# A change to a kernel

A Trainium2 kernel in Tile for eight cores. Each change is traced through the code before it is run; then its result is given, and at the end why.

## The inputs

From the reference program:

~~~python
kernel_name = 'mk_hybrid_d1_jaxref_r4_c8ff23'
~~~

The reference program's inputs, by name, type and shape, before any split over the cores:

~~~text
L0_attn_a_x: bfloat16 [2, 2048, 512]
L0_attn_a_conv_w: bfloat16 [3, 512, 384]
L0_attn_a_conv_b: bfloat16 [384]
L0_attn_a_wq: bfloat16 [128, 8, 64]
L0_attn_a_bq: bfloat16 [8, 64]
L0_attn_a_wk: bfloat16 [128, 8, 64]
L0_attn_a_bk: bfloat16 [8, 64]
L0_attn_a_wv: bfloat16 [128, 8, 64]
L0_attn_a_bv: bfloat16 [8, 64]
L0_attn_a_wo: bfloat16 [8, 64, 128]
L0_attn_a_bo: bfloat16 [128]
L0_attn_a_proj_w: bfloat16 [128, 512]
L0_attn_a_proj_b: bfloat16 [512]
L0_attn_b_Wq: bfloat16 [512, 512]
L0_attn_b_Wk: bfloat16 [512, 512]
L0_attn_b_Wv: bfloat16 [512, 512]
L0_attn_b_Wo: bfloat16 [512, 512]
L0_ffn_A: bfloat16 [8, 64, 512]
L0_ffn_B: bfloat16 [8, 512, 64]
L0_ffn_Wr: bfloat16 [8, 512]
L0_ffn_br: bfloat16 [8]
~~~

## The kernel

This version passes the check below.

~~~python
import math
from contextlib import ExitStack
import concourse.bass as bass
from concourse import mybir
BF = mybir.dt.bfloat16
F32 = mybir.dt.float32
U32 = mybir.dt.uint32
ALU = mybir.AluOpType
AF = mybir.ActivationFunctionType
AX = mybir.AxisListType.X
NCH = 4
LIMIT = 60.0
SW = 194
def input_shard_spec():
    return {}
class Plan:
    LAG = 0.2
    def __init__(self):
        self.free = {"pe": 0.0, "act": 0.0, "dve": 0.0, "pool": 0.0}
        self.live = []
        self.now = self.end = 0.0
        self.last = self.entry = self.dry = None
    def charge(self, eng, cost):
        if self.dry is not None:
            self.dry.append(eng)
            return
        begin = max(self.now, self.free.get(eng, 0.0))
        self.free[eng] = self.end = begin + cost
    def probe(self, stream):
        first, self.dry = [], []
        for _ in stream:
            first.append(self.dry[0] if self.dry else None)
            self.dry = []
        first.append(self.dry[0] if self.dry else None)
        self.dry = None
        return first
    def start(self, at, *parts, rank=0, eng=None, bias=0.0):
        def stream():
            for g in parts:
                self.entry.steps = None
                if callable(g):
                    g = g()
                if isinstance(g, tuple):
                    first, g = g
                    if first:
                        self.entry.steps = iter(first[1:] + [None])
                        self.entry.eng = first[0]
                    yield self.now
                if g is not None:
                    yield from g
        entry = Stream()
        entry.bias = bias
        entry.ready, entry.gen, entry.rank, entry.steps, entry.eng, entry.base = at, stream(), rank, None, eng, eng
        self.live.append(entry)
        return entry
    def after(self, *entries, lag=0.0):
        while any(e in self.live for e in entries):
            yield self.now + 0.3
        yield self.now + lag
    def begin(self, e):
        if e.eng is None:
            return e.ready
        if e.eng == "any":
            return max(e.ready, min(self.free["act"], self.free["dve"]))
        return max(e.ready, self.free[e.eng])
    def run(self, until=None):
        while self.live and (until is None or until in self.live):
            e = min(self.live, key=lambda e: (self.begin(e) + e.bias, e.rank))
            self.now = self.end = e.ready
            self.entry = e
            started = e.steps
            try:
                t = next(e.gen)
                e.ready = self.end + self.LAG if t is None else t
                if e.steps is None:
                    e.eng = e.base
                elif started is e.steps:
                    e.eng = next(e.steps, None)
            except StopIteration:
                self.live.remove(e)
class Stream:
    pass
class Metered:
    def __init__(self, plan, eng, key):
        self.plan, self.eng, self.key, self.last = plan, eng, key, None
    def __getattr__(self, name):
        f = getattr(self.eng, name)
        if name == "partition_id":
            return f
        def call(*args, **kw):
            p = self.plan
            if p.dry is not None:
                return p.charge(self.key, 0.0)
            if p.last is not self.key and p.end > p.now:
                p.now = p.end + p.LAG
            p.last = self.key
            o = args[0] if args else kw["out"]
            src = args[1] if len(args) > 1 and hasattr(args[1], "shape") else kw.get("in_", o)
            n = 1
            for d in (src if name in ("tensor_reduce", "bn_stats") else o).shape[1:]:
                n *= d
            if self.key == "pe":
                n = 128 if name == "transpose" else n
                c = max(n * 0.00048, 0.03)
            elif self.key == "act":
                c = 0.055 + 0.00084 * n
            elif self.key == "dve":
                fast = src.dtype == BF and name not in ("bn_stats", "copy_predicated")
                c = 0.07 + (0.00052 if fast else 0.00104) * n + (0.06 if n < 32 else 0.0)
            else:
                c = 0.5
            p.charge(self.key, c)
            return f(*args, **kw)
        return call
def kernel(tc, ins, outs):
    nc = tc.nc
    out = outs[0]
    plan = Plan()
    pe, act, dve, pool, sp = nc.tensor, nc.scalar, nc.vector, nc.gpsimd, nc.sync
    i = {k.replace("L0_", ""): v for k, v in ins.items()}
    x = i["attn_a_x"]
    cap = lambda *s: (slice(None),) * len(s)
    with ExitStack() as es:
        cst = es.enter_context(tc.sbuf_pool(name="cst", bufs=1))
        wk = es.enter_context(tc.sbuf_pool(name="wk", bufs=4))
        mix = es.enter_context(tc.sbuf_pool(name="mix", bufs=1))
        def T(name, shape, dt=BF):
            return cst.tile(shape, dt, name=name)
        def M(name, shape, kb, dt=BF, **kw):
            return mix.tile(shape, dt, name=name, offset=int(1024 * kb), **kw)
        act.preload_act_table_set("natural_log_exp_and_others")
        pid = sp.partition_id()
        b_id = pid // 4
        c_id = pid % 4
        x_all = M("x_all", [128, NCH, 512], 29)
        xv = x.rearrange("b (j c p) d -> b c p j d", j=4, c=4)[bass.ds(b_id, 1), bass.ds(c_id, 1)]
        xv = xv.rearrange("b c p j d -> (b c p) j d")
        sp.dma_start(out=x_all[:, 0:1, :], in_=xv[:, 0:1, :])
        cw = M("cw", [128, 3, 4, 384], 20)
        cwv = i["attn_a_conv_w"].rearrange("w (k p) m -> p w k m", p=128)
        for w in range(2):
            act.dma_start(out=cw[:, w], in_=cwv[:, w])
        xh = T("xh", [8, 512])
        xf = x.rearrange("b t d -> (b t) d")
        base = b_id * 2048 + c_id * 128
        sp.dma_start(out=xh[0:2, :], in_=xf[bass.ds((base + 4094) % 4096, 2), :])
        for j in range(1, NCH):
            sp.dma_start(out=xh[2 * j : 2 * j + 2, :], in_=xf[bass.ds(base + (512 * j - 2), 2), :])
        sp.dma_start(out=cw[:, 2], in_=cwv[:, 2])
        sp.dma_start(out=x_all[:, 1:4, :], in_=xv[:, 1:4, :])
        wqa, wka, wva = (M("wqa" if n == 0 else "wka" if n == 1 else "wva", [128, 512], 54 + n) for n in range(3))
        for t, n in ((wqa, "wq"), (wka, "wk"), (wva, "wv")):
            sp.dma_start(out=t[:], in_=i["attn_a_" + n].rearrange("d h k -> d (h k)"))
        brow = T("brow", [13, 128])
        sp.dma_start(out=brow[0:3, :], in_=i["attn_a_conv_b"].rearrange("(m p) -> m p", p=128))
        sp.dma_start(out=brow[3:7, :], in_=i["attn_a_bq"].rearrange("(m h) k -> m (h k)", h=2))
        sp.dma_start(out=brow[7:11, :], in_=i["attn_a_bv"].rearrange("(m h) k -> m (h k)", h=2))
        sp.dma_start(out=brow[11:12, :], in_=i["attn_a_bo"].rearrange("(m p) -> m p", p=128))
        woa = T("woa", [128, 4, 128])
        sp.dma_start(out=woa[:], in_=i["attn_a_wo"].rearrange("(m h) k o -> (h k) m o", h=2))
        pw = T("pw", [128, 512])
        sp.dma_start(out=pw[:], in_=i["attn_a_proj_w"][:, :])
        pb = T("pb", [128, 512])
        sp.dma_start(out=pb[:], in_=i["attn_a_proj_b"].rearrange("(o d) -> o d", o=1).partition_broadcast(128))
        brr = T("brr", [128, 8])
        sp.dma_start(out=brr[:], in_=i["ffn_br"].rearrange("(o d) -> o d", o=1).partition_broadcast(128))
        wr = T("wr", [8, 512])
        sp.dma_start(out=wr[:], in_=i["ffn_Wr"][:, :])
        araw = M("araw", [128, 4, 512], 16)
        sp.dma_start(out=araw[:], in_=i["ffn_A"].rearrange("(m e) r d -> (e r) m d", e=2))
        braw_in, braw = M("braw_in", [128, 8, 4, 64], 8), M("braw", [128, 4, 8, 64], 12)
        sp.dma_start(out=braw_in[:].rearrange("p e o r -> p e (o r)"), in_=i["ffn_B"].rearrange("e (p o) r -> p e (o r)", o=4))
        wqk, wqk_in = M("wqk", [128, 4, 8, 2, 64], 41.25), M("wqk_in", [128, 4, 2, 512], 0)
        sp.dma_start(out=wqk_in[:, :, 0, :], in_=i["attn_b_Wq"].rearrange("(k p) m -> p k m", p=128))
        sp.dma_start(out=wqk_in[:, :, 1, :], in_=i["attn_b_Wk"].rearrange("(k p) m -> p k m", p=128))
        wvb, wob = T("wvb", [128, 4, 512]), T("wob", [128, 4, 512])
        sp.dma_start(out=wvb[:], in_=i["attn_b_Wv"].rearrange("(k p) m -> p k m", p=128))
        sp.dma_start(out=wob[:], in_=i["attn_b_Wo"].rearrange("(k p) m -> p k m", p=128))
        idf = T("idf", [128, 128])
        dve.memset(idf[:], 0.0)
        pool.affine_select(out=idf[:], in_=idf[:], compare_op=ALU.not_equal, fill=1.0, base=0, pattern=[[-1, 128]], channel_multiplier=1)
        cmask = T("cmask", [128, 512])
        dve.memset(cmask[:], 0.0)
        pool.affine_select(out=cmask[:], in_=cmask[:], compare_op=ALU.is_ge, fill=-1e9, base=0, pattern=[[0, 4], [-1, 128]], channel_multiplier=1)
        eps, neghalf = T("eps", [128, 1], F32), T("neghalf", [128, 1], F32)
        dve.memset(neghalf[:], -0.5)
        dve.memset(eps[:], 1e-5)
        pool.tensor_copy(braw[:], braw_in[:].rearrange("p e o r -> p o e r"))
        for q in range(2):
            pool.tensor_copy(wqk[:, :, :, q, :], wqk_in[:, :, q, :].rearrange("p k (r d) -> p k r d", d=64))
        iota8 = T("iota8", [128, 8], F32)
        pool.iota(iota8[:], pattern=[[1, 8]], base=0, channel_multiplier=0, allow_small_or_imprecise_dtypes=True)
        one, fut = T("one", [128, 2, 128]), T("fut", [128, 2, 128])
        dve.memset(one[:], 1.0)
        pool.affine_select(out=fut[:], in_=one[:], compare_op=ALU.is_gt, fill=0.0, base=0, pattern=[[0, 2], [-1, 128]], channel_multiplier=1)
        hm = T("hm", [8, 8], F32)
        dve.memset(hm[:], 1.0)
        dve.memset(hm[0:2, 0:1], 0.0)
        dve.memset(hm[0:2, 4:5], 0.0)
        e_sel = T("e_sel", [128, 255])
        dve.memset(e_sel[:], 0.0)
        dve.memset(e_sel[:, 127:128], 1.0)
        send = [T(f"send{j}", [128, 8, SW]) for j in range(NCH)]
        recv = [T(f"recv{j}", [128, 8, SW]) for j in range(NCH)]
        crecv = [T(f"crecv{j}", [128, 8, 64]) for j in range(NCH)]
        orecv = [T(f"orecv{j}", [128, 8, 512]) for j in range(NCH)]
        vha = M("vha", [128, NCH, 8, 65], 49.25)
        dve.memset(vha[:, :, :, 64:65], 1.0)
        for j in range(NCH):
            dve.memset(send[j][:, :, 128:SW].rearrange("p s (h v) -> p s h v", v=33)[:, :, :, 32:33], 1.0)
        xnT = M("xnT", [128, 4, NCH, 130], 33)
        x2 = [T(f"x2_{j}", [128, 512], F32) for j in range(NCH)]
        bias, biasb, bqs = T("bias", [128, 12], F32), T("biasb", [128, 12]), T("bqs", [128, 4], F32)
        pbx = M("pbx", [128, 512], 37.25, F32)
        AT, BS = T("AT", [128, 4, 512]), T("BS", [128, 4, 512])
        wrT = T("wrT", [128, 4, 8])
        qs = T("qs", [128, NCH, 512])
        kp = [T(f"kp{j}", [128, 4, 512]) for j in range(NCH)]
        for j in range(NCH):
            pool.memset(kp[j][:].rearrange("p u t -> p (u t)").bitcast(U32), 0)
        shared = [t[:] for t in recv + crecv + orecv]
        cc = es.enter_context(tc.collective(replica_groups=[list(range(8))], shared_outs=shared, sems=12))
        psum = es.enter_context(tc.psum_pool(name="ps", bufs=1))
        bank = [psum.tile([128, 512], F32, name=f"bank{n}", offset=2048 * n) for n in range(8)]
        pair = {}
        def join(n):
            if n not in pair:
                pair[n] = psum.tile([128, 2, 512], F32, name=f"pair{n}", offset=4096 * n)
        def split(*banks):
            for b in banks:
                bank[b] = psum.tile([128, 512], F32, name=f"bank{b}_again", offset=2048 * b)
        scr = [T(f"scr{j}", [128, 3, 1024]) for j in range(NCH)]
        tiny = [T(f"tiny{j}", [128, 256], F32) for j in range(NCH)]
        tiny_n = [0] * NCH
        def view(flat, shape, dt):
            n = 1
            for d in shape:
                n *= d
            if dt == BF and flat.dtype != BF:
                flat = flat.bitcast(BF)
            flat = flat[:, 0:n]
            if len(shape) == 1:
                return flat
            names = "abcd"[: len(shape)]
            return flat.rearrange(f"p ({' '.join(names)}) -> p {' '.join(names)}", **dict(zip(names, shape)))
        late_phase = [False]
        spinning = [False]
        def spin(n, cols=512):
            for _ in range(n):
                nc.tensor.matmul(bank[7][:, 0:cols], lhsT=idf[:], rhs=cmask[:, 0:cols], start=True, stop=True, skip_group_check=True)
        class Banks:
            def __init__(self, *banks, j=0):
                self.banks, self.n, self.j, self.m = banks, 0, j, 0
            def __call__(self, shape, dt=F32):
                b = self.banks[self.n % len(self.banks)]
                self.n += 1
                if spinning[0] and plan.dry is None:
                    begin = plan.end + plan.LAG if plan.last != "pe" and plan.end > plan.now else plan.now
                    spin(max(0, min(int((begin - plan.free["pe"]) * 0.6 / 0.131), 12)), 256)
                return view(bank[b][:], shape[1:], dt)
            def sm(self, n, dt=F32):
                at = tiny_n[self.j]
                tiny_n[self.j] += n
                a = tiny[self.j][:, at : at + n]
                return a if dt == F32 else a.bitcast(dt)
            def sb(self, shape, dt=BF):
                self.m += 1
                return view(scr[self.j][:, self.m % 3, :], shape[1:], dt)
        def evac(o, i_):
            if plan.dry is not None:
                return plan.charge("any", 0.0)
            n = 1
            for d in o.shape[1:]:
                n *= d
            fast = i_.dtype == BF
            a = max(plan.free.get("act", 0), plan.now) + 0.055 + 0.00084 * n + (1.0 if late_phase[0] else 0.0)
            d = max(plan.free.get("dve", 0), plan.now) + 0.07 + (0.00052 if fast else 0.00104) * n
            (act.copy if a < d else dve.tensor_copy)(o, i_)
        pe, act, dve = Metered(plan, pe, "pe"), Metered(plan, act, "act"), Metered(plan, dve, "dve")
        mpool = Metered(plan, pool, "pool")
        ready = set()
        def need(name):
            while name not in ready and plan.dry is None:
                yield plan.now + 0.2
        def until(t):
            while plan.now < t and plan.dry is None:
                yield t
        def setup_bias(ps):
            tp = ps([128, 128], BF)
            pe.transpose(tp[:, 0:13], brow[:], idf[0:13, 0:13])
            dve.tensor_copy(bias[:], tp[:, 0:12])
            dve.tensor_copy(biasb[:], bias[:])
            yield
            pq = ps([128, 8])
            for m in range(4):
                pe.matmul(pq[:, m : m + 1], lhsT=wqa[:, m * 128 : (m + 1) * 128], rhs=biasb[:, 0:1], start=True, stop=True)
                pe.matmul(pq[:, 4 + m : 5 + m], lhsT=wva[:, m * 128 : (m + 1) * 128], rhs=biasb[:, 2:3], start=True, stop=True)
            yield
            dve.tensor_tensor(bqs[:], pq[:, 0:4], bias[:, 3:7], ALU.add)
            dve.tensor_scalar(bqs[:], bqs[:], 0.125, None, ALU.mult)
            dve.tensor_tensor(biasb[:, 7:11], pq[:, 4:8], bias[:, 7:11], ALU.add)
            ready.add("bias")
        def setup_pb(ps):
            po = ps([128, 1])
            for m in range(4):
                pe.matmul(po[:], lhsT=woa[:, m, :], rhs=biasb[:, 7 + m : 8 + m], start=(m == 0), stop=(m == 3))
            yield
            bob = ps.sb([128, 128])
            dve.tensor_scalar(bob[:], po[:].broadcast_to([128, 128]), bias[:, 11:12], None, ALU.add)
            yield
            pp = ps([128, 512])
            pe.matmul(pp[:], lhsT=bob[:], rhs=pw[:], start=True, stop=True)
            dve.tensor_tensor(pbx[:], pp[:], pb[:], ALU.add)
            for j in range(NCH):
                pool.tensor_tensor(x2[j][:], x_all[:, j, :], pbx[:], ALU.add)
            ready.add("pb")
        def setup_ffn(ps):
            for k2 in range(2):
                tp = ps([128, 2, 4, 128], BF)
                for k in range(2):
                    for m in range(4):
                        pe.transpose(tp[:, k, m, :], araw[:, m, (2 * k2 + k) * 128 : (2 * k2 + k + 1) * 128], idf[:])
                yield
                evac(AT[:, 2 * k2 : 2 * k2 + 2, :], tp[:].rearrange("p k m n -> p k (m n)"))
        def setup_ffn2(ps):
            for m2 in range(2):
                tp = ps([128, 2, 4, 128], BF)
                for m in range(2):
                    for o in range(4):
                        mm = 2 * m2 + m
                        pe.transpose(tp[:, m, o, :], braw[:, o, 2 * mm : 2 * mm + 2, :].rearrange("p e r -> p (e r)"), idf[:])
                yield
                evac(BS[:, 2 * m2 : 2 * m2 + 2, :].rearrange("p m (n o) -> p m o n", o=4), tp[:])
            tp = ps([128, 4, 8], BF)
            for k in range(4):
                pe.transpose(tp[:, k, :], wr[:, k * 128 : (k + 1) * 128], idf[0:8, 0:8])
            yield
            dve.tensor_copy(wrT[:], tp[:])
            ready.add("ffn")
        def layernorm(src, ps, n=128, on_pool=False):
            st = ps.sm(6)
            mv = ps.sm(2)
            rs = ps.sm(2)
            xn = ps.sb([128, 512])
            dve.bn_stats(st[0:n], src)
            dve.bn_aggr(mv[0:n], st[0:n])
            if on_pool:
                dve.tensor_scalar(rs[0:n, 0:1], mv[0:n, 1:2], 1e-5, None, ALU.add)
            yield
            if on_pool:
                mpool.tensor_tensor(rs[0:n, 1:2], rs[0:n, 0:1], neghalf[0:n], ALU.pow)
            else:
                act.activation(rs[0:n, 0:1], mv[0:n, 1:2], AF.Ln, bias=eps[0:n], scale=1.0)
                act.activation(rs[0:n, 1:2], rs[0:n, 0:1], AF.Exp, scale=-0.5)
            yield
            dve.tensor_scalar(xn[0:n], src, mv[0:n, 0:1], rs[0:n, 1:2], ALU.subtract, ALU.mult)
            return xn
        def transpose512(src, dst, ps):
            tp = ps([128, 4, 128], BF)
            for k in range(4):
                pe.transpose(tp[:, k, :], src[:, k * 128 : (k + 1) * 128], idf[:])
            yield
            evac(dst, tp[:])
            yield
        def halo(ps):
            xn = yield from layernorm(xh[:], ps, 8)
            yield
            xm = ps.sb([128, 512])
            dve.tensor_scalar(xm[0:8], xn[0:8], hm[:, bass.ds(dpid, 1)], None, ALU.mult)
            tp = ps([128, 4, 8], BF)
            for k in range(4):
                pe.transpose(tp[:, k, :], xm[0:8, k * 128 : (k + 1) * 128], idf[0:8, 0:8])
            yield
            dve.tensor_copy(xnT[:, :, :, 0:2], tp[:].rearrange("p k (j t) -> p k j t", t=2))
            ready.add("halo")
        def stage_a_ln(j, ps):
            xn = yield from layernorm(x_all[:, j, :], ps)
            yield from transpose512(xn, xnT[:, :, j, 2:130], ps)
        def stage_a(j, ps, mid=()):
            yield from need("halo")
            if j == 0 and plan.dry is None:
                spin(3)
            yield from until(9.3)
            pc = ps([128, 3, 128])
            yield
            for m in range(3):
                for w in range(3):
                    for k in range(4):
                        pe.matmul(pc[:, m, :], lhsT=cw[:, w, k, m * 128 : (m + 1) * 128], rhs=xnT[:, k, j, w : w + 128], start=(w == 0 and k == 0), stop=(w == 2 and k == 3))
            yield
            qkvT = ps.sb([128, 3, 128])
            evac(qkvT[:], pc[:])
            yield
            qk = ps.sb([128, 8, 128])
            ph = [ps([128, 4, 128]) for q in range(2)]
            for q, wt in ((0, wqa), (1, wka)):
                for m in range(4):
                    pe.matmul(ph[q][:, m, :], lhsT=wt[:, m * 128 : (m + 1) * 128], rhs=qkvT[:, q, :], start=True, stop=True)
            yield
            yield from need("bias")
            dve.scalar_tensor_tensor(qk[:, 0:4, :], ph[0][:], 0.125, bqs[:].unsqueeze(2).broadcast_to([128, 4, 128]), ALU.mult, ALU.add)
            evac(qk[:, 4:8, :], ph[1][:])
            yield
            pv = ps([128, 512])
            pe.matmul(pv[:], lhsT=qkvT[:, 2, :], rhs=wva[:], start=True, stop=True)
            yield
            vh = vha[:, j]
            evac(vh[:, :, 0:64], pv[:].rearrange("p (h d) -> p h d", h=8))
            yield
            sc = [ps([128, 4, 128]) for r in range(2)]
            for r in range(2):
                pe.matmul(sc[r][:].rearrange("p m s -> p (m s)"), lhsT=idf[:], rhs=cmask[:], start=True, stop=False, skip_group_check=True)
            for m in range(4):
                for r in range(2):
                    pe.matmul(sc[r][:, m, :], lhsT=qk[64 * r : 64 * r + 64, m, :], rhs=qk[64 * r : 64 * r + 64, 4 + m, :], start=False, stop=True, skip_group_check=True)
            yield
            nm = ps.sm(8)
            p = ps.sb([128, 8, 128])
            for r in range(2):
                dve.tensor_reduce(nm[:, 4 * r : 4 * r + 4], sc[r][:], AX, ALU.max, negate=True)
            yield
            for h in range(8):
                act.activation(p[:, h, :], sc[h // 4][:, h % 4, :], AF.Exp, bias=nm[:, h : h + 1], scale=1.0)
            yield
            tp = ps([128, 8, 128], BF)
            for h in range(8):
                pe.transpose(tp[:, h, :], p[:, h, :], idf[:])
            yield
            pT = ps.sb([128, 8, 128])
            evac(pT[:], tp[:])
            yield from mid
            ctx = ps.sb([128, 4, 2, 64])
            yield
            cx = [ps([128, 4, 65]) for r in range(2)]
            for r in range(2):
                for m in range(4):
                    pe.matmul(cx[r][:, m, :], lhsT=pT[:, 4 * r + m, :], rhs=vh[:, 2 * m + r, :], start=True, stop=True, skip_group_check=True)
            yield
            for r in range(2):
                rc = ps.sm(4)
                dve.reciprocal(rc[:], cx[r][:, :, 64])
                dve.tensor_tensor(ctx[:, :, r, :], cx[r][:, :, 0:64], rc[:].unsqueeze(2).broadcast_to([128, 4, 64]), ALU.mult)
            yield
            tp = ps([128, 4, 128], BF)
            for m in range(4):
                pe.transpose(tp[:, m, :], ctx[:, m].rearrange("p r d -> p (r d)"), idf[:])
            yield
            cxT = ps.sb([128, 4, 128])
            evac(cxT[:], tp[:])
            yield
            pm = ps([128, 128])
            for m in range(4):
                pe.matmul(pm[:], lhsT=woa[:, m, :], rhs=cxT[:, m, :], start=(m == 0), stop=(m == 3))
            yield
            mh = ps.sb([128, 128])
            evac(mh[:], pm[:])
            yield
            po = ps([128, 512])
            pe.matmul(po[:], lhsT=mh[:], rhs=pw[:], start=True, stop=True)
            yield
            yield from need("pb")
            dve.tensor_tensor(x2[j][:], po[:], x2[j][:], ALU.add)
            yield
        def ffn(src, dst, ps, on_pool=False):
            xn = yield from layernorm(src, ps, on_pool=on_pool)
            xT = ps.sb([128, 4, 128])
            yield from transpose512(xn, xT[:], ps)
            yield from need("ffn")
            pl = ps([128, 8])
            for k in range(4):
                pe.matmul(pl[:], lhsT=xT[:, k, :], rhs=wrT[:, k, :], start=(k == 0), stop=(k == 3))
            lg = ps.sm(8)
            mx = ps.sm(8)
            ix = ps.sm(8, U32)
            yield
            dve.tensor_tensor(lg[:], pl[:], brr[:], ALU.add)
            ph = ps([128, 512])
            for k in range(4):
                pe.matmul(ph[:], lhsT=xT[:, k, :], rhs=AT[:, k, :], start=(k == 0), stop=(k == 3))
                if k == 1:
                    yield
            dve.max_with_indices(mx[:], ix[:], lg[:])
            sm = ps.sm(4)
            dve.tensor_copy(sm[:, 2:3], ix[:, 0:1])
            g = ps.sm(8)
            dve.tensor_scalar(g[:], iota8[:], sm[:, 2:3], None, ALU.is_equal)
            dve.tensor_scalar(sm[:, 0:1], mx[:, 0:1], -1.0, math.log(64.0), ALU.mult, ALU.add)
            ex = ps.sm(8)
            act.activation(ex[:], lg[:], AF.Exp, bias=sm[:, 0:1], scale=1.0, accum_out=sm[:, 1:2])
            yield
            hs = ps.sb([128, 8, 64])
            dve.tensor_tensor(hs[:], ph[:].rearrange("p (e r) -> p e r", e=8), g[:].unsqueeze(2).broadcast_to([128, 8, 64]), ALU.mult)
            yield
            hT = ps.sb([128, 4, 128])
            yield from transpose512(hs[:].rearrange("p e r -> p (e r)"), hT[:], ps)
            py = ps([128, 512])
            for k in range(4):
                pe.matmul(py[:], lhsT=hT[:, k, :], rhs=BS[:, k, :], start=(k == 0), stop=(k == 3))
                if k % 2:
                    yield
            dve.reciprocal(sm[:, 3:4], sm[:, 1:2])
            dve.scalar_tensor_tensor(dst, py[:], sm[:, 3:4], src, ALU.mult, ALU.add)
            yield
        def qkv(j, ps):
            xn = yield from layernorm(x2[j][:], ps)
            xT = ps.sb([128, 4, 128])
            yield from transpose512(xn, xT[:], ps)
            for r2 in range(2):
                yield
                ph = ps([128, 4, 128])
                for r in range(4):
                    for k in range(4):
                        pe.matmul(ph[:, r, :], lhsT=wqk[:, k, 4 * r2 + r].rearrange("p q d -> p (q d)"), rhs=xT[:, k, :], start=(k == 0), stop=(k == 3))
                yield
                evac(send[j][:, 4 * r2 : 4 * r2 + 4, 0:128], ph[:])
            pv = ps([128, 512])
            for k in range(4):
                pe.matmul(pv[:], lhsT=xT[:, k, :], rhs=wvb[:, k, :], start=(k == 0), stop=(k == 3))
            yield
            evac(send[j][:, :, 128:SW].rearrange("p s (h d) -> p s h d", h=2)[:, :, :, 0:32], pv[:].rearrange("p (s h d) -> p s h d", s=8, h=2))
        nrm = T("nrm", [128, 2, 4], F32)
        def norms(j):
            dve.tensor_tensor(sq[j], recv[j][:, :, 0:128], recv[j][:, :, 0:128], ALU.mult)
            yield
            pn = Banks(MISC)([128, 8, 4])
            for r in range(8):
                pe.matmul(pn[:, r, :], lhsT=sq[j][:, r, :], rhs=ind[:], start=True, stop=True, skip_group_check=True)
            yield
            new = nrm[:] if j == 0 else guard_s.sm(8).rearrange("p (b g) -> p b g", b=2)
            dve.tensor_reduce(new, pn[:].rearrange("p (b c) g -> p b g c", b=2), AX, ALU.max)
            if j > 0:
                dve.tensor_tensor(nrm[:], nrm[:], new, ALU.max)
        inc = [0] * NCH
        def exchange_qkv(j):
            inc[j] = cc.remote_dma_broadcast_einops(recv[j][:], send[j][:], remote_sem=cc.sems[j], rearrange="R p S f -> S p R f")
        def unpack(j):
            cc.wait_inc(cc.sems[j], inc[j], acquire=[recv[j][:]])
            for b in range(2):
                pool.tensor_copy(qs[64 * b : 64 * b + 64, j, :].rearrange("p (c t) -> p c t", c=4), recv[j][0:64, 4 * b : 4 * b + 4, 0:128])
                for h in range(2):
                    u = 2 * b + h
                    pool.tensor_copy(kp[j][32 * u : 32 * u + 32, u, :].rearrange("p (c t) -> p c t", c=4), recv[j][64 + 32 * h : 96 + 32 * h, 4 * b : 4 * b + 4, 0:128])
        ACC, MISC = 2, 3
        guard_s = Banks(j=1)
        sq = [send[j][:, :, 0:128] for j in range(NCH)]
        ind = T("ind", [128, 4])
        dve.memset(ind[:], 0.0)
        for g in range(4):
            dve.memset(ind[32 * g : 32 * g + 32, g : g + 1], 1.0)
        unsafe, unsafe_i = T("unsafe", [128, 1]), T("unsafe_i", [1, 1], mybir.dt.int32)
        TV = T("TV", [128, 2, 66])
        sfx = M("sfx", [128, 16, 128], 12)
        pool.memset(sfx[:], 1.0)
        pool.affine_select(out=sfx[:], in_=sfx[:], compare_op=ALU.is_gt, fill=0.0, base=0, pattern=[[-1, 16], [0, 128]], channel_multiplier=1)
        csend_all = M("csend_all", [128, NCH, 8, 64], 16)
        csend = [csend_all[:, j] for j in range(NCH)]
        osend_all = M("osend_all", [128, NCH, 512], 20)
        osend = [osend_all[:, j] for j in range(NCH)]
        queue, ends, step, pairs = [], [], [0], []
        tiny_att = Banks(j=0)
        def scores(j, b, parts):
            s = pair[pairs[step[0] % len(pairs)]]
            step[0] += 1
            for h in range(2):
                for t, at in parts:
                    r = max(0, t - 4 * j)
                    pe.matmul(s[:, h, at : at + 512 - 128 * r], lhsT=kp[t // 4][:, 2 * b + h, t % 4 * 128 : t % 4 * 128 + 128], rhs=qs[:, j, r * 128 : 512], start=True, stop=True, skip_group_check=True)
            return s
        def weights(j, b, parts, s):
            p = M("pt", [128, 2, 512], 0, bufs=6)
            n = 512 - 128 * max(0, parts[0][0] - 4 * j) if len(parts) == 1 else 512
            plan.now = plan.end
            act.activation(p[:, :, 0:n], s[:, :, 0:n], AF.Exp, scale=2048.0**-0.5)
            ends.append(plan.end)
            for t, at in parts:
                if t < 4 * j:
                    continue
                o = p[:, :, at : at + 128]
                if j < 2:
                    dve.copy_predicated(o, fut[:].bitcast(mybir.dt.uint16), one[:])
                else:
                    mpool.affine_select(out=o, in_=o, compare_op=ALU.is_ge, fill=1.0, base=0, pattern=[[0, 2], [1, 128]], channel_multiplier=-1)
            queue.append((j, b, parts, p))
        acc = [None]
        def values(j, b, parts, p):
            if parts[0][0] == 0:
                acc[0] = Banks(ACC)([128, 4, 2, 33])
            for h in range(2):
                for t, at in parts:
                    r = max(0, t - 4 * j)
                    for q in range(r, 4):
                        last = t - 4 * j == (0, 1, 1, 3)[q]
                        pe.matmul(acc[0][:, q, h, :], lhsT=p[:, h, at + (q - r) * 128 : at + (q - r + 1) * 128], rhs=recv[t // 4][:, 4 * b + t % 4, 128 + 33 * h : 161 + 33 * h], start=(t == 0 and h == 0 and q == 0), stop=last, skip_group_check=True)
            if parts[-1][0] == 4 * j + 3:
                if j >= 2:
                    suffix(j, b, acc[0], False)
                    normalise(j, b, acc[0])
                else:
                    dve.tensor_copy(raw[j][b][:], acc[0])
        def suffix(j, b, a, first):
            for r in range(4):
                pe.matmul(a[:, r].rearrange("p h d -> p (h d)"), lhsT=sfx[:, 4 * j + r, :], rhs=TV[:, b, :], start=(first and r == 0), stop=True, skip_group_check=True)
        def normalise(j, b, a):
            rc = tiny_att.sm(8).rearrange("p (q h) -> p q h", h=2)
            dve.reciprocal(rc[:], a[:, :, :, 32])
            dve.tensor_tensor(csend[j][:, 4 * b : 4 * b + 4, :].rearrange("p c (h d) -> p c h d", h=2), a[:, :, :, 0:32], rc[:].unsqueeze(3).broadcast_to([128, 4, 2, 32]), ALU.mult)
        def late(j):
            for b in range(2):
                a = Banks(MISC)([128, 4, 2, 33])
                suffix(j, b, a, True)
                yield
                dve.tensor_tensor(raw[j][b][:], a[:], raw[j][b][:], ALU.add)
                normalise(j, b, raw[j][b][:])
        def attention(j, flush=False):
            for b in range(2):
                units = [[(t, 0)] for t in range(4 * j + 1)] + [[(4 * j + 2, 0)], [(4 * j + 1, 0), (4 * j + 3, 384)]]
                for parts in units:
                    weights(j, b, parts, scores(j, b, parts))
                    depth = len(pairs)
                    if len(queue) > depth:
                        plan.now = plan.end = max(plan.free["pe"], ends[-1 - depth] + plan.LAG)
                        if queue[0][2][0][0] > 0 or len(queue) > depth + 1 or depth < 3:
                            values(*queue.pop(0))
                            if len(queue) > depth:
                                values(*queue.pop(0))
                    yield (ends[-depth] if len(ends) >= depth else 0.0) + plan.LAG
            while flush and queue:
                plan.now = plan.end = ends[-len(queue)] + plan.LAG
                values(*queue.pop(0))
        def guard():
            m2 = guard_s.sm(2)
            dve.tensor_reduce(m2, nrm[:].rearrange("p b (g h) -> p g b h", g=2), mybir.AxisListType.XY, ALU.max)
            mb = T("guard_mb", [128, 2])
            dve.tensor_copy(mb[:], m2)
            yield
            pr = Banks(MISC)([128, 2, 128])
            for g in range(2):
                pe.matmul(pr[0:1, g, :], lhsT=mb[:, g : g + 1], rhs=idf[:], start=True, stop=True, skip_group_check=True)
            yield
            m1 = guard_s.sm(4)
            dve.tensor_reduce(m1[0:1, 0:2], pr[0:1], AX, ALU.max)
            dve.tensor_tensor(m1[0:1, 2:3], m1[0:1, 0:1], m1[0:1, 1:2], ALU.mult)
            dve.tensor_scalar(m1[0:1, 3:4], m1[0:1, 2:3], LIMIT * LIMIT * 2048.0, None, ALU.is_le)
            bad = T("guard_bad", [1, 1])
            dve.tensor_scalar(bad[:], m1[0:1, 3:4], -1.0, 1.0, ALU.mult, ALU.add)
            dve.tensor_copy(unsafe_i[:], bad[:])
            yield
            pu = Banks(MISC)([128, 1])
            pe.matmul(pu[:], lhsT=ones[:], rhs=bad[:], start=True, stop=True)
            yield
            dve.tensor_copy(unsafe[:], pu[:])
        def merge(j):
            for b in range(2):
                o = csend[j][:, 4 * b : 4 * b + 4, :]
                dve.copy_predicated(o, unsafe[:].bitcast(mybir.dt.uint16).unsqueeze(2).broadcast_to([128, 4, 64]), slow[:, 4 * j : 4 * j + 4, b, :])
        def guarded():
            flag = nc.values_load(unsafe_i[0:1, 0:1], min_val=0, max_val=1)
            scale = 2048.0**-0.5
            with tc.If(flag > 0):
                nc.vector.memset(step1[:], 1.0)
                nc.gpsimd.affine_select(out=step1[:], in_=step1[:], compare_op=ALU.is_ge, fill=0.0, base=1920, pattern=[[-1, 3968]], channel_multiplier=1)
                with tc.For_i(0, 16, 1) as tile:
                    for u in range(4):
                        b, h = u // 2, u % 2
                        for j in range(NCH):
                            ps = pair[0 if j < 2 else 2][:, j % 2, :]
                            nc.tensor.matmul(ps, lhsT=qs[:].rearrange("p j t -> p (j t)")[:, bass.ds(tile * 128, 128)], rhs=kp[j][:, u, :], start=True, stop=True)
                            nc.vector.tensor_tensor(sl_s[:, j * 512 : (j + 1) * 512], ps, step1[:, bass.ds(tile * -128 + (1920 + 512 * j), 512)], ALU.mult)
                        nc.vector.tensor_reduce(sl_m[:, 0:1], sl_s[:], AX, ALU.max, negate=True)
                        nc.vector.tensor_scalar(sl_m[:, 1:2], sl_m[:, 0:1], scale, None, ALU.mult)
                        nc.scalar.activation(sl_p[:], sl_s[:], AF.Exp, bias=sl_m[:, 1:2], scale=scale)
                        for g in range(2):
                            pt = view(pair[3][:, g, :], (8, 128), BF)
                            for t in range(8):
                                nc.tensor.transpose(pt[:, t, :], sl_p[:, (8 * g + t) * 128 : (8 * g + t + 1) * 128], idf[:])
                            nc.vector.tensor_copy(sl_t[:, 8 * g : 8 * g + 8, :], pt)
                        po = bank[MISC][:, 0:33]
                        for t in range(16):
                            nc.tensor.matmul(po, lhsT=sl_t[:, t, :], rhs=recv[t // 4][:, 4 * b + t % 4, 128 + 33 * h : 161 + 33 * h], start=(t == 0), stop=(t == 15))
                        nc.vector.reciprocal(sl_m[:, 2:3], po[:, 32:33])
                        nc.vector.tensor_scalar(slow[:, bass.ds(tile, 1), b, 32 * h : 32 * h + 32], po[:, 0:32].unsqueeze(1), sl_m[:, 2:3], None, ALU.mult)
        def clear_slow():
            pool.memset(slow[:].rearrange("p t b d -> p (t b d)").bitcast(U32), 0)
        def exchange(j):
            merge(j)
            n = cc.remote_dma_broadcast_einops(crecv[j][:], csend[j], remote_sem=cc.sems[4 + j], rearrange="R p S f -> S p R f")
            cc.wait_inc(cc.sems[4 + j], n, acquire=[crecv[j][:]])
        def tail(j, ps, busy):
            late_phase[0] = busy
            cT = ps.sb([128, 4, 128])
            yield from transpose512(crecv[j][:].rearrange("p r f -> p (r f)"), cT[:], ps)
            po = ps([128, 512])
            for k in range(4):
                pe.matmul(po[:], lhsT=cT[:, k, :], rhs=wob[:, k, :], start=(k == 0), stop=(k == 3))
                if k % 2:
                    yield
            dve.tensor_tensor(x2[j][:], po[:], x2[j][:], ALU.add)
            yield
            yield from ffn(x2[j][:], osend[j], ps, busy)
            if plan.dry is None:
                finish(j)
        def finish(j):
            n = cc.remote_dma_broadcast_einops(orecv[j][:], osend[j], remote_sem=cc.sems[8 + j], repeat="R p f -> S p R f")
            cc.wait_inc(cc.sems[8 + j], n, acquire=[orecv[j][:]])
            ov = out.rearrange("b (j c p) d -> j p b c d", j=4, c=4)[j]
            for b in range(2):
                sp.dma_start(out=ov[:, b], in_=orecv[j][:, 4 * b : 4 * b + 4, :])
        def totals():
            ptv = Banks(MISC)([128, 2, 66])
            for t in range(16):
                pe.matmul(ptv[:], lhsT=e_sel[:, 127 - t : 255 - t], rhs=recv[t // 4][:].rearrange("p (b c) f -> p b c f", b=2)[:, :, t % 4, 128:SW], start=(t == 0), stop=(t == 15))
                if t % 8 == 7:
                    yield
            dve.tensor_copy(TV[:], ptv[:])
        def chain(j, ps, also=(), mid=()):
            yield from stage_a_ln(j, ps)
            for g in also:
                yield
                yield from g
            yield from stage_a(j, ps, mid)
            yield from ffn(x2[j][:], x2[j][:], ps)
            yield from qkv(j, ps)
            if plan.dry is None:
                exchange_qkv(j)
        ones = T("ones", [1, 128])
        dve.memset(ones[:], 1.0)
        step1 = M("step1", [128, 3968], 41.25)
        sl_s, sl_p, sl_t, sl_m = M("sl_s", [128, 2048], 49.25, F32), M("sl_p", [128, 2048], 29), M("sl_t", [128, 16, 128], 33), T("sl_m", [128, 4], F32)
        raw = [[M(f"raw{j}_{b}", [128, 4, 2, 33], 24 + 1.25 * (2 * j + b), F32) for b in range(2)] for j in range(2)]
        slots = [Banks(2 * j, 2 * j + 1, j=j) for j in range(NCH)]
        slow = M("slow", [128, 16, 2, 64], 37.25)
        E = mybir.EngineType
        es.enter_context(tc.manual_schedule(engines={E.PE, E.Activation, E.DVE, E.Pool}))
        start, after, run = plan.start, plan.after, plan.run
        h_tail = plan.probe(tail(0, Banks(0, 1), True))
        tiny_n[0], late_phase[0] = 0, False
        dpid = nc.vector.partition_id()
        spin(12)
        h0 = start(6.0, halo(slots[2]), rank=-1)
        c0 = start(5.2, (None, chain(0, slots[0], (), setup_ffn2(slots[0]))), rank=0)
        c1 = start(9.6, (None, chain(1, slots[1])), rank=1)
        c2 = start(9.7, after(h0), (None, chain(2, slots[2])), rank=2)
        set_up = until(10.5), setup_bias(slots[3]), setup_pb(slots[3]), until(14.5), setup_ffn(slots[3])
        c3 = start(9.8, (None, chain(3, slots[3], set_up)), rank=3, bias=-0.4)
        def use(n):
            if n not in pairs:
                join(n)
                pairs.append(n)
        start(0, after(c2), lambda: use(2))
        start(0, after(c3), lambda: use(3))
        u0, u1, u2, u3 = (start(30.0, after(c, lag=1.9), lambda j=j: unpack(j)) for j, c in enumerate((c0, c1, c2, c3)))
        start(45.0, clear_slow)
        a1 = start(30.0, after(c0, c1, u0, u1, lag=1.6), lambda: use(0), attention(0), attention(1), rank=9, eng="pe", bias=0.3)
        n0 = start(30.0, after(c1, u3, lag=1.6), totals())
        n1 = start(30.0, after(n0, c0, c1, c2), norms(0), norms(1), norms(2), norms(3), guard())
        a2 = start(30.0, after(a1, c2, u2, n0), attention(2), rank=9, eng="pe")
        x1 = start(30.0, after(n1, a1, c3, lag=3.0), lambda: (use(2), use(3)), guarded)
        l1 = start(30.0, after(a1, x1, lag=1.0), late(0), lambda: exchange(0), late(1), lambda: exchange(1))
        t0 = start(30.0, after(l1, lag=3.0), (h_tail, tail(0, Banks(MISC, j=0), True)))
        t1 = start(30.0, after(t0), (h_tail, tail(1, Banks(MISC, j=1), True)))
        a3 = start(30.0, after(a2, n0, u3), attention(3, True), rank=9, eng="pe")
        x2_ = start(30.0, after(a2, lag=3.0), lambda: exchange(2))
        t2 = start(30.0, after(x2_, a3, lag=1.0), lambda: split(0, 1), (h_tail, tail(2, Banks(0, 1, j=2), False)))
        def keep_spinning():
            split(7)
            spinning[0] = True
        start(30.0, after(a3), keep_spinning)
        x3 = start(30.0, after(a3, lag=0.7), lambda: exchange(3))
        t3 = start(30.0, after(x3, lag=3.0), lambda: split(4, 5), (h_tail, tail(3, Banks(4, 5, j=3), False)))
        for nm in "c0 c1 c2 c3 a1 x1 l1 a2 t0 t1 a3 t2 t3".split():
            if nm in locals():
                run(locals()[nm]); print("PLAN", nm, round(plan.now,1), {k: round(v,1) for k, v in plan.free.items()})
        run(); print("PLAN end", plan.end)
~~~

## The check

Each version is built for the chip and then run in the instruction-level simulator with its race detector on. The run must end, and the outputs must be finite and agree with the reference within bounds. A version can fail by a data race, a semaphore race, a deadlock, NaN or inf, wrong values, a read of memory that it has not written, or a refusal by the build. The simulator fills memory that was never written with NaN and refuses most reads of bytes that still belong to an earlier tile. Tile gives a tile its slot at its first write; tiles of one tag take their slots in the order in which the code first writes them, while other ready work may be reordered; a deadlock over slots is found when the kernel is built.

## Change 1, to the kernel above

~~~diff
--- before.py
+++ after.py
@@ -737,7 +737,7 @@
         dpid = nc.vector.partition_id()
         spin(12)
         h0 = start(6.0, halo(slots[2]), rank=-1)
-        c0 = start(5.2, (None, chain(0, slots[0], (), setup_ffn2(slots[0]))), rank=0)
+        c0 = start(5.2, (None, chain(0, slots[0], (), setup_ffn2(slots[0]))), rank=0, bias=-0.4)
         c1 = start(9.6, (None, chain(1, slots[1])), rank=1)
         c2 = start(9.7, after(h0), (None, chain(2, slots[2])), rank=2)
         set_up = until(10.5), setup_bias(slots[3]), setup_pb(slots[3]), until(14.5), setup_ffn(slots[3])
~~~

### Trace

1. The diff has one hunk: `c0 = start(5.2, (None, chain(0, ...)), rank=0, bias=-0.4)`. `start` already takes `bias` and sets `entry.bias`. The value is used only in `run`, in `key=lambda e: (self.begin(e) + e.bias, e.rank)`. No buffer, bank, semaphore, tag, shape or index changes. The order in which c0's instructions are emitted against the other streams changes, and with it the plan's clock and the act/dve choice in `evac`.

2. Can the polls spin for ever? `need` yields `plan.now + 0.2` and `now` becomes `e.ready`, so each poll raises c0's key by 0.2. Any stream with a finite key is reached. The same holds for `until` and `after`. The trace ends.

3. First trips by hand. c0 at 5.2: `bn_stats` to 5.80, `bn_aggr` to 5.93, ready 6.13, key 5.73. Before the change h0 (6.0) went ahead here; now c0's Ln/Exp go first, ready 6.45, key 6.05. h0 at 6.0 does its stats on DVE to 6.73. c0 then does its scale to 7.07 and transposes to 7.52, ready 7.72. h0 does Ln/Exp at 6.93 and its scale to 7.58. c0 evacuates to 8.05, key 7.85. h0 at 7.78 does `xm` and transposes to 8.83, ready 9.03. c0 polls "halo" at keys 7.85, 8.05, ... 8.85; h0 at 9.03 writes `xnT[:, :, :, 0:2]` and adds "halo". c0 at key 9.05 continues. So `xnT[:, :, 0, 0:130]` is fully written before the convolution reads it.

4. `spin(3)` in c0's `stage_a` writes `bank[7]`, which belongs to `slots[3]`. Could it now overwrite live data of c3? The spin comes at key 9.05; c3 starts at 9.8 with bias -0.4, so key 9.4, and first takes bank 6. The spin is emitted first, and Tile orders the same-bank accesses. The `until(9.3)` is already past at now 9.45. Closed.

5. Does c0 share rotating state with another stream? `slots[0]` is used by c0 and by `setup_ffn2(slots[0])`, which runs inside c0 through `yield from mid`. The halo and c2 share `slots[2]`, ordered by `after(h0)`. Banks 0 and 1 are joined only by `use(0)`, behind `after(c0, c1, u0, u1, ...)`. Rotation and the tiny counter of stream 0 keep their sequence.

6. Flags: `bqs` is guarded by `need("bias")`, `x2[0]` by `need("pb")`, `BS` and `wrT` by "ffn". `AT` is not: "ffn" is added by `setup_ffn2` inside c0, while `AT` is written by `setup_ffn` in c3 after `until(14.5)`. Can an earlier c0 read `AT` unwritten? `setup_ffn` is two rounds of eight transposes (about 0.5 each) and an evacuation, so it is emitted around key 17. c0's convolution alone is 36 × 0.061 = 2.2, ending near 11.9. Then come q/k, v, scores, two reductions, eight Exp (about 1.3), transposes and evacuation, near 21; `setup_ffn2`, context, projection and layernorm follow, so the read of `AT` is past 25. A gain of 0.4 per step does not accumulate, since ready times are not biased. A margin of many microseconds remains.

7. `totals` and `norms(2)` read `recv[2]`, but n0 waits only for c1 and u3, and n1 for n0 and the c streams. Could c2 now end after c3? c3 carries the set-up and begins its convolution after about 17; c3's bias is unchanged. c0's preference costs c2 tenths against several microseconds. u2 stays before u3. u0 becomes earlier if anything.

8. `late(1)` reads `raw[1][1]`, possibly still queued when a1 ends. x1 has lag 3.0, l1 lag 1.0, and `late(0)` goes first; a2 needs about four units of roughly 1 to drain the queue. x1 also waits for n1 and c3, which do not come earlier with c0. An earlier a1 can only widen this gap. An earlier a1 may start with fewer pairs; then `depth < 3` pops at once, and at most five `pt` entries lie in six slots.

9. Overlaid memory: `raw` (24 KiB up) reuses `cw`, `sfx` reuses `braw`, `pt` reuses `wqk_in` and `braw_in`. `braw` is last read in `setup_ffn2`, which c0 now reaches no later. a1 also waits for c1 and the unpacks, so `raw` is not written before c3's convolution by a shift of 0.4.

10. Exchanges: every core emits the same order, each `unpack` follows its `exchange_qkv` by `after(c)`, and each uses its own `cc.sems[j]`. No wait gains a second source.

11. Weighing: the riskiest access is the `AT` read with no flag, closed by `until(14.5), setup_ffn(slots[3])` against c0's long stage. After it, the order u2 before u3. Neither is near its edge, so the forecast is a pass with a slightly different schedule.

Verdict before the run: it passes the check (chance of passing: 90 in 100).

### Result

The version failed with a data race.

~~~text
concourse.bass_interp.WorkerRaceCondition: Worker process crashed during simulation: 1 (exit code 1), 2 (exit code 1), 3 (exit code 1), 4 (exit code 1), 5 (exit code 1), 6 (exit code 1), 7 (exit code 1), 8 (exit code 1)
Worker 1 raised bass_rust.RaceCondition: Multi-core race on recv1_187: prior op issued by core 0, current op issued by core 0 (detected on core 0)
READ(recv1_187) without proper synchronization with prior op WRITE(recv1_187) that updates collective_1_88 to 2, but this READ only waited on collective_1_88 >= 0.
Prior Instruction I-1179 :  PL RemoteDMABroadcastHostgenTriggerAnt wait:S[Activation_88]>=96 out=[dt.bfloat16@recv1_187_set:[[1552, 128], [1, 1552]]] in=[dt.bfloat16@send1_183_set:[[1552, 128], [1, 1552]]] contiguous_bytes=388 remote_sem=102 remote_sem_name=collective_1_88 local_sem_update=SyncUpdate(sync_type='semaphore', id=128, ant_name='DMAHOSTGEN3_88', update_mode='sem-add-imm', update_value=16, update_reg=None) src_stride_d=388 src_stride_i=262144 src_stride_j=0 dst_stride_s=388 dst_stride_i=262144 dst_stride_j=0 dim_i=128 dim_j=1 dst_shared=False cce=0 cce_dtype=0 replica_group_size=8 p [cut]
Current Instruction I-1187 :  PE Matmult wait:S[DMAHOSTGEN3_88]>=16 out=[dt.float32@bank3_234_set:[[512, 128], [1, 132]]] in=[dt.bfloat16@recv1_187_set+128:[[1552, 128], [776, 2], [1, 66]], dt.bfloat16@e_sel_179_set+123:[[255, 128], [1, 128]]] start_tensor_calc=False stop_tensor_calc=False tile_size=(128, 128) tile_position=(0, 0) ldweights=False  layer=timed_kernel
Prior Instruction Traceback:
File "kernel.py", line 772, in kernel
run(locals()[nm]); print("PLAN", nm, round(plan.now,1), {k: round(v,1) for k, v in plan.free.items()})
File "kernel.py", line 73, in run
t = next(e.gen)
File "kernel.py", line 50, in stream
yield from g
File "kernel.py", line 724, in chain
exchange_qkv(j)
~~~

## Trying a fix

The current instruction, a PE Matmult, reads recv1 with e_sel at offset 123. In totals() that is 127 - t with t = 4, the first read of recv[1]. It waited only on collective_1 >= 0, while the prior broadcast from exchange_qkv(1) raises that semaphore by 2 per sender; the tail of that prior line is cut. Only unpack(1) announces the count, through acquire=[recv[1][:]], but n0 waits for c1 and u3, not u1. The bias on c0 puts c1 behind both c0 and c3. Likely u3 was already done when c1 ended, so n0 went on after its lag of 1.6, before u1 with 1.9. Step 7 weighed this gap for recv[2] only. totals() reads all four buffers, so n0 needs every unpack; n1, a2 and x1 inherit that order. c1 stays, for bank 3.

~~~diff
--- before.py
+++ after.py
@@ -752,5 +752,5 @@
         start(45.0, clear_slow)
         a1 = start(30.0, after(c0, c1, u0, u1, lag=1.6), lambda: use(0), attention(0), attention(1), rank=9, eng="pe", bias=0.3)
-        n0 = start(30.0, after(c1, u3, lag=1.6), totals())
+        n0 = start(30.0, after(c1, u0, u1, u2, u3, lag=1.6), totals())
         n1 = start(30.0, after(n0, c0, c1, c2), norms(0), norms(1), norms(2), norms(3), guard())
         a2 = start(30.0, after(a1, c2, u2, n0), attention(2), rank=9, eng="pe")
~~~

Every wait_inc on recv[0] to recv[3] is now emitted before totals() reads them, and norms and guarded follow n0. The bias on c0 stays. No cycle arises, since each unpack waits only for its own chain. The new risk is order: n0 moves later, and a2 with it, while late(1) relies on a2 having written raw[1][1]. n1 starts after n0 too and x1 adds 3.0, so that gap should hold; another order hidden by the first fault is possible. Chance of passing: 85 in 100.

The patched version passed the check.

The pass confirms that `n0` waiting for every unpack removes the reported race, and the check found no second fault in this schedule; it was not run on a chip. It cures the fault and keeps the bias. Keeping `c1` in the list adds nothing for bank 3, since `u1` already waits for c1. "The bias on c0 puts c1 behind both c0 and c3" is likely at most: no end times are printed. Still on timing alone are, for instance, the reads of `AT` and that of `raw[1][1]` in `late(1)`.

## Why change 1 failed

The rule comes from the settled behaviour of `cc.wait_inc`: by default it executes nothing and only declares a count, and this core's later reads and writes of the buffers in `acquire=` wait for it. Before the change, only the planned times put `unpack(1)` ahead of `totals`: n0 overtakes u1 once c1 ends roughly 1.6 or more after c3. Dropping the bias alone would restore just that lucky timing.

On a chip this would do harm: the matmul waits only on `DMAHOSTGEN3_88`, this core's own send, and on `collective_1_88 >= 0`, so peers' slices may not have landed and `TV` can be wrong (not run). The Trainium skill's DMA page makes the full completion count the only sign that data has landed.

The trace in hindsight. Step 7 went wrong. It quoted the decisive fact, "n0 waits only for c1 and u3", then weighed only `recv[2]`, by c2 against c3, and passed over u0 in a clause. It never asked about `recv[1]`, although `totals` reads `recv[t // 4]` for t up to 15. Nor did it ask whether `after(c1, ...)` covers `recv[1]`; c1 ends with the send, while the acquire sits in u1. It closed on "several microseconds" estimated for c2, with no estimate for c1, which now competes unbiased against both c0 and c3.

Step 10 checked that `unpack` follows the send, not that it precedes every reader. Step 11 then ranked the `AT` read and the order of u2 and u3 as the risks and called neither near its edge, so the order of u1 and n0, which failed, was never weighed.

Step 6 left the unflagged `AT` read resting on timing; that was not the reported fault, and the patched version leaves it so. Its reason that a gain of 0.4 "does not accumulate, since ready times are not biased" does not hold: the bias enters every pick in `run`, and ready times follow from engine clocks that those picks set. The "tenths" of step 7 have no other support.

To carry over. When a change shifts stream priorities in an emission plan like this one, list for each reader of a remotely written buffer whether it waits, directly or through another stream, for the stream that emits the acquiring `cc.wait_inc`; the sender's end and a margin of planned time do not order it.
